# A change to a kernel

A Trainium2 kernel in raw Bass for eight cores. Each change is traced through the code before it is run; then its result is given, and at the end why.

## The inputs

From the reference program:

~~~python
kernel_name = 'mk_cond_resid_d2_seqx_r8_f7ff6c'
~~~

The reference program's inputs, by name, type and shape, before any split over the cores:

~~~text
x: float32 [128, 32, 512]
itok_B_78_3631: int32 [128]
itok_B_2_6: int32 [128]
L0_cond_log_dt: float32 [32]
L0_cond_C: float32 [32, 64, 2]
L0_cond_log_A_real: float32 [32, 64]
L0_cond_A_imag: float32 [32, 64]
L0_cond_D: float32 [32]
L1_cond_W_gate: float32 [1376, 512]
L1_cond_W_up: float32 [1376, 512]
L1_cond_W_down: float32 [512, 1376]
L1_cond_A_gate: float32 [1, 16, 16, 512]
L1_cond_B_gate: float32 [1, 16, 1376, 16]
L1_cond_A_up: float32 [1, 16, 16, 512]
L1_cond_B_up: float32 [1, 16, 1376, 16]
L1_cond_A_down: float32 [1, 16, 16, 1376]
L1_cond_B_down: float32 [1, 16, 512, 16]
~~~

## The kernel

This version passes the check below. Parts that the changes do not touch are left out, as marked.

~~~python
from contextlib import ExitStack
import concourse.bass as bass
from concourse import mybir
F32 = mybir.dt.float32
F16 = mybir.dt.float16
I32 = mybir.dt.int32
ALU = mybir.AluOpType
ACT = mybir.ActivationFunctionType
P = 128
CORES = 8
NB_ALL, NH, NL = 128, 32, 512
NB = NB_ALL // CORES
TOK = NB * NH
NST = 64
FF = 1376
R = 16
NAD = 16
KL = NL // P
FT = (FF + P - 1) // P
# ... lines 20 to 27 stand in the diff
KZ = 2 * CHUNK + NL
STRIP = KZ - CHUNK
# ... lines 30 to 35 stand in the diff
O_SCALE = S_ACT * S_W
assert S_T * S_W == 0.5 * G_SCALE and S_T2 * S_W == 0.5 * O_SCALE
TWO_PI = 6.283185307179586
# ... lines 39 to 42 left out
TURN = 6.283185
# ... lines 44 to 47 left out
EXP_C = [0.00139411, 0.00836917, 0.04166635, 0.16666505, 0.5, 1.0]
WP = 2 * KL * P
WD0 = 2 * KL * FF
# ... lines 51 to 57 stand in the diff
assert sorted(ORDER) == list(range(len(PIECES))) and len(SPLIT_AT) == FT
C_PAR, C_D = 0, 5 * NH
C_LAG = C_D + NH
C_LPOS = C_LAG + NE
C_TMASK = C_LPOS + XCOL
C_HPI = C_TMASK + GT
# ... lines 64 to 68 left out
N_SMALL = C_ID + P
# ... lines 70 to 72 left out
NEARLY = 3
BANKS = ((0, 1), (2, 3), (6, 7), (5, 4))
WARM = (28, 22)
AHEAD = 8
DOWN_BANK = (4, 0, 1, 2, 3)
def build(nc, small, ints, xr, xa, wall, a_tab, b_tab, ad_tab, bd_tab, out):
    ctx = ExitStack()
    with ctx:
        def sb(name, shape, dt):
            return ctx.enter_context(nc.sbuf_tensor(name, shape, dt))
        def sem(name):
            return ctx.enter_context(nc.semaphore(name))
        kd = nc.dram_tensor("kd", [NHG * 2, KZ * HG], F16, kind="Internal").ap()
        small_sb = sb("small_sb", [P, N_SMALL], F32)
        ints_sb = sb("ints_sb", [P, N_INT], I32)
        idx = sb("idx", [P, NIDX], I32)
# ... lines 89 to 108 stand in the diff
        XR = NH * 4 * NB * 2
        xr_hl = early[:, 0:2 * XR].rearrange("p (e h n) -> p e h n", e=2, h=NH)
        xr_h, xr_l = xr_hl[:, 0], xr_hl[:, 1]
        strips2 = early[:, 2 * XR:2 * XR + 2 * HG * STRIP].rearrange("p (s n h) -> p s n h", s=2, h=HG)
        strips_late = ad_hl[:].rearrange("p q m e b r -> p (q m e b r)")[:, 0:HG * STRIP]
        strips = [strips2[:, 0], strips2[:, 1], strips_late.rearrange("p (n h) -> p n h", h=HG), strips2[:, 0]]
        act = early[:, 0:2 * FT * TOK].rearrange("p (m e n) -> p m e n", m=FT, e=2)
# ... lines 116 to 141 stand in the diff
            c0[0] += n
            assert c0[0] <= 62 * NH
            return chain[:, c0[0] - n:c0[0]]
# ... lines 145 to 149 left out
        lpos = small_sb[:, C_LPOS:C_TMASK]
# ... lines 151 to 166 left out
        def term(x4, o, i):
            return x4[:, (2 * o + i) * NH:(2 * o + i + 1) * NH]
        ps = ctx.enter_context(nc.psum_tensor("ps", [P, 8, 512], F32))
        K_BANK = (0, 1, 2, 3)
        Y_BANK = (4, 5, 6, 4)
# ... lines 172 to 178 stand in the diff
        s_xa = [sem(f"x_in{g}") for g in range(NHG)]
        s_xr = [sem(f"xr_in{i}") for i in range(NHG)]
        s_w = [sem(f"w_in{i}") for i in range(NRAW)]
        s_gb = [sem(f"b_in{i}") for i in range(2)]
        s_idx, s_zero, s_issued = sem("idx_ready"), sem("zeros_ready"), sem("gather_issued")
        s_v, s_a = sem("vector_step"), sem("trig_ready")
        s_mag, s_exp = sem("decay_exponents_ready"), sem("decays_ready")
        s_theta, s_fac2 = sem("angles_ready"), sem("second_factors_ready")
        s_k, s_kh, s_kl = [sem(n) for n in ("kernels_summed", "kernel_high", "kernel_low")]
        s_kz = sem("kernel_zeros_stored")
        s_kw = [sem(f"kernel_stored{i}") for i in range(NHG)]
        s_strip = [sem(f"strips_in{i}") for i in range(NHG)]
        s_xrh, s_xrs, s_xrc = [sem(n) for n in ("xr_high", "xr_scaled", "xr_copied")]
        s_xrl, s_xrd = sem("xr_low"), sem("last_xr_low")
        s_y, s_ym, s_x1, s_xh, s_xl = [sem(n) for n in ("conv_done", "conv_masked", "x1_ready", "x1_high", "x1_low")]
# ... lines 194 to 211 stand in the diff
            n = PIECES[ORDER[i]][1]
            return wraw[:, i % NRAW, 0:n]
        def split_views(i):
# ... lines 215 to 220 left out
            return ORDER.index(piece) + 1
        def turned_a(i, half):
# ... lines 223 to 234 stand in the diff
        def strip_load(eng, g, e):
            src = bass.AP(kd.tensor, (g * 2 + e) * KZ * HG, [[HG, CHUNK], [1, STRIP * HG]])
            eng.dma_start(strips[g][e * CHUNK:(e + 1) * CHUNK].rearrange("p n h -> p (n h)"),
# ... lines 238 to 241 left out
        def _(dve):
            v = nc.vector
            at = V
            def op(name, ins):
                at[name] = len(at) + 1
                ins.then_inc(s_v, 1)
            def after(name):
                dve.wait_ge(s_v, at[name])
            def bc(x, m):
                return x.unsqueeze(2).to_broadcast([x.shape[0], x.shape[1], m])
            stt, ts, tt = v.scalar_tensor_tensor, v.tensor_scalar, v.tensor_tensor
            between = [
# ... lines 254 to 256 left out
                ("c10", lambda: ts(term(c4, 1, 0), c_b, -2.0, None, ALU.mult)),
                ("a_im2", lambda: tt(u3, a_im, a_im, ALU.mult)),
# ... lines 259 to 269 stand in the diff
                    if name == "c00":
                        dve.wait_ge(s_small, 16 * N_SMALL_DMA)
                    if name in needs:
# ... lines 273 to 412 left out
            def xr_copy(q):
                if q < NHG - 1:
                    dve.wait_ge(s_xrl, q + 1)
                else:
                    dve.wait_ge(s_xrd, 1)
                heads = slice(q * HG, (q + 1) * HG)
                v.tensor_copy(xr_hl[CHUNK:P, :, heads].rearrange("p e h n -> p e (h n)"),
                              xr_hl[0:CHUNK, :, heads].rearrange("p e h n -> p e (h n)")).then_inc(s_xrc, 1)
            def xr_low(q):
                dve.wait_ge(s_xrh, q + 1)
                heads = slice(q * HG, (q + 1) * HG)
                v.scalar_tensor_tensor(xr_l[0:CHUNK, heads].rearrange("p h n -> p (h n)"),
                                       xr_raw[:, q * XR // NHG:(q + 1) * XR // NHG], S_X,
                                       xr_h[0:CHUNK, heads].rearrange("p h n -> p (h n)"),
                                       ALU.mult, ALU.subtract).then_inc(s_xrd, 1)
# ... lines 428 to 438 left out
            xr_copy(1)
            def w_low(i):
# ... lines 441 to 457 stand in the diff
                    v.scalar_tensor_tensor(a_part(1, i, half), turned_a(i, half), S_W, a_part(0, i, half), ALU.mult,
# ... lines 459 to 522 stand in the diff
                v.scalar_tensor_tensor(bd_hl[:, 1], bd_raw, S_W, bd_hl[:, 0], ALU.mult, ALU.subtract).then_inc(s_bdl, 1)
            done = EARLY
            for m in range(FT):
                rows = slice(0, fsize(m))
# ... lines 527 to 530 left out
                v.scalar_tensor_tensor(af[rows, m % 2], ps[rows, BANKS[m % len(BANKS)][1], :], S_ACT / G_SCALE,
                                       sg[rows, m % 2], ALU.mult, ALU.mult).then_inc(s_af, 1)
                dve.wait_ge(s_acth, m + 1)
                v.tensor_tensor(act[rows, m, 1], af[rows, m % 2], act[rows, m, 0], ALU.subtract).then_inc(s_actl, 1)
                for _ in SPLIT_AT[m]:
                    w_low(done)
                    done += 1
                if m == 8:
# ... lines 539 to 553 stand in the diff
        @block.scalar
        def _(act_e):
            s = nc.scalar
            def xr_high(q):
                raw = xr_raw[:, q * XR // NHG:(q + 1) * XR // NHG]
                act_e.wait_ge(s_xr[q], 16)
                s.activation(xr_h[0:CHUNK, q * HG:(q + 1) * HG].rearrange("p h n -> p (h n)"), raw, ACT.Copy,
                             scale=S_X).then_inc(s_xrh, 1)
            def xr_scaled(q):
                raw = xr_raw[:, q * XR // NHG:(q + 1) * XR // NHG]
                act_e.wait_ge(s_xrh, q + 1)
                s.activation(raw, raw, ACT.Copy, scale=S_X).then_inc(s_xrs, 1)
            def w_high(i):
                hi, _ = split_views(i)
                p = ORDER[i]
                act_e.wait_ge(s_w[i % NRAW], 16 * (i // NRAW + 1))
# ... lines 570 to 576 stand in the diff
                s.activation(sin_t[i][:, :, FAC1], theta[i][:, :, FAC1], ACT.Sin, scale=-TURN).then_inc(s_a, 1)
                s.activation(sin_t[i][:, :, FAC2], theta[i][:, :, FAC2], ACT.Sin, bias=bias2,
                             scale=-TURN).then_inc(s_a, 1)
                act_e.wait_ge(s_v, V[f"size{i}"])
                s.activation(cos_t[i], turns[i][:, :, FAC1], ACT.Sin, bias=half_pi, scale=-TURN).then_inc(s_a, 1)
            def decays(i):
                act_e.wait_ge(s_mag, i + 1)
                s.activation(mag[i], mag[i], ACT.Exp).then_inc(s_exp, 1)
            def kernel_high(i):
                act_e.wait_ge(s_k, i + 1)
# ... lines 587 to 593 stand in the diff
            act_e.wait_ge(s_v, V["turn_step"])
            s.activation(sin1, th1, ACT.Sin, scale=-TURN).then_inc(s_a, 1)
            s.activation(cos1, ab1, ACT.Sin, bias=half_pi, scale=-TURN).then_inc(s_a, 1)
# ... lines 597 to 603 stand in the diff
            xr_high(2)
            sines(2)
            kernel_high(1)
            sines(3)
            act_e.wait_ge(s_kl, 2)
# ... lines 609 to 613 left out
            act_e.wait_ge(s_kl, 3)
            kernel_store(s, 2)
            kernel_high(3)
# ... lines 617 to 654 stand in the diff
                act_e.wait_ge(s_gu, m + 1)
                if m >= 2:
                    act_e.wait_ge(s_af, m - 1)
                s.activation(sg[rows, m % 2], ps[rows, BANKS[m % len(BANKS)][0], :], ACT.Silu,
                             scale=1 / G_SCALE).then_inc(s_sg, 1)
                act_e.wait_ge(s_af, m + 1)
                s.activation(act[rows, m, 0], af[rows, m % 2], ACT.Copy).then_inc(s_acth, 1)
# ... lines 662 to 664 left out
                if m == 4:
                    act_e.wait_ge(s_gad, 16 * NB)
                    for q in range(NGRP):
                        raw = ad_raw[:, q * G4:(q + 1) * G4]
                        s.activation(ad_hl[:, q, :, 0].rearrange("p m b r -> p b m r"),
                                     raw.rearrange("p b (m r) -> p b m r", r=R), ACT.Copy,
                                     scale=S_W).then_inc(s_adh, 1)
                        act_e.wait_ge(s_adh, q + 1)
                        s.activation(raw, raw, ACT.Copy, scale=S_W).then_inc(s_ads, 1)
                if m == 8:
                    act_e.wait_ge(s_gbd, 16 * NGRP)
# ... lines 676 to 682 stand in the diff
            def kernel_sum(i):
                pe.wait_ge(s_v, V[f"factors{i}"])
                pe.wait_ge(s_fac2, i + 1)
                for h in range(HG):
                    mm(ps[0:CA, K_BANK[i], h:HG * CC:HG], g1[i][:, h, :], fac2[i][:, h, :],
                       start=(h == 0), stop=False, skip_group_check=True)
                mm(ps[0:CA, K_BANK[i], 0:HG], onehot, d_row[:, i * HG:(i + 1) * HG],
# ... lines 690 to 696 stand in the diff
            def conv(g, heads=range(HG)):
                pe.wait_ge(s_xrc, g + 1)
                if g == 2:
                    pe.wait_ge(s_al, 2)
                if g == 3:
                    pe.wait_ge(s_x1, 1)
                pe.wait_ge(s_strip[g], 32)
                for hh in heads:
                    h = g * HG + hh
                    for o in range(-1, 2 * KL - 1):
# ... lines 707 to 719 stand in the diff
                f = fsize(m)
                pe.wait_ge(s_wl, split_count(m))
                if m >= len(BANKS):
                    pe.wait_ge(s_af, m - len(BANKS) + 1)
                for g in halves:
                    if BANKS[m % len(BANKS)][g] == T_BANK:
                        pe.wait_ge(s_tf, 1)
                    o = ps[0:f, BANKS[m % len(BANKS)][g], :]
# ... lines 728 to 734 stand in the diff
            def early_gate_up(m, hg):
                heads = slice(hg * HG, (hg + 1) * HG)
# ... lines 737 to 762 stand in the diff
                if i == 0:
                    pe.wait_ge(s_small, 16 * N_SMALL_DMA)
                else:
                    pe.wait_ge(s_kl, 2)
                for c in range(2 * KL):
                    k, g = c // 2, c % 2
                    bank = ps[:, A_BANK[i] + k // 2, :].rearrange("p (k q g n) -> p k q g n", k=2, q=2, g=2)
                    last = mm(bank[:, k % 2, :, g],
                              a_rows[:, i, g * NL + k * P:g * NL + (k + 1) * P], eye,
                              start=(c % 4 == 0), stop=(c % 4 == 3), skip_group_check=True)
                last.then_inc(s_at, 1)
# ... lines 774 to 789 left out
            pe.wait_ge(s_xl, NHG)
            for q in range(NGRP):
                for k in range(KL):
# ... lines 793 to 813 stand in the diff
                lora_up(m)
            def lora_down_in(m):
                kf = fsize(m)
                for q in range(NGRP):
# ... lines 818 to 839 stand in the diff
            for m in range(AHEAD):
                pe.wait_ge(s_actl, m + 1)
                lora_down_in(m)
            for k in range(2):
                pe.wait_ge(s_af, DOWN_AFTER[k] + 1)
                for m in range(AHEAD):
                    if k == 0:
                        pe.wait_ge(s_wl, split_count(FT + m * NL // WP))
                    down(k, m)
            for m in range(AHEAD, FT):
                pe.wait_ge(s_actl, m + 1)
                lora_down_in(m)
                pe.wait_ge(s_wl, split_count(FT + m * NL // WP))
# ... lines 853 to 857 left out
            pe.wait_ge(s_t2l, 1)
# ... lines 859 to 865 left out
        def _(sp):
            sp.dma_start(small_sb[:, C_PAR:C_D], small[:, C_PAR:C_D]).then_inc(s_par, 16)
            sp.dma_start(small_sb[:, C_D:], small[:, C_D:]).then_inc(s_small, 16)
            sp.dma_start(ints_sb[:], ints).then_inc(s_small, 16)
            def w_load(i):
                c, n = PIECES[ORDER[i]]
                if i >= NRAW:
                    sp.wait_ge(s_wl, i - NRAW + 1)
                sp.dma_start(raw_view(i), wall[:, c:c + n]).then_inc(s_w[i % NRAW], 16)
            for q in range(NHG):
                n = XR // NHG
                sp.dma_start(xr_raw[:, q * n:(q + 1) * n], xr[:, q * n:(q + 1) * n]).then_inc(s_xr[q], 16)
            sp.wait_ge(s_zero, 2)
            sp.dma_start(kd[:, 0:(P - 1) * HG], kd_zeros).then_inc(s_kz, 16)
# ... lines 880 to 891 stand in the diff
                strip_load(sp, i, 0)
                strip_load(sp, i, 1)
            x_load(2)
            sp.wait_ge(s_kw[NHG - 1], 16)
# ... lines 896 to 929 stand in the diff
            sp.wait_ge(s_out, 16 * (KL + 1))
        @block.gpsimd
        def _(pool):
            g = nc.gpsimd
            g.memset(zrow[:], 0.0).then_inc(s_zero, 1)
            g.memset(kd_zeros, 0.0).then_inc(s_zero, 1)
            pool.wait_ge(s_small, 16 * N_SMALL_DMA)
            adp, base = ints_sb[:, NB:NB + NIDX], ints_sb[:, NB + NIDX:]
            g.tensor_scalar(idx[:, 0:NB], adp[:, 0:NB], float(P), None, ALU.mult).then_inc(s_idx, 1)
            g.tensor_scalar(idx[:, NB:], adp[:, NB:], float(R), None, ALU.mult).then_inc(s_idx, 1)
            pool.wait_ge(s_idx, 2)
            g.tensor_tensor(idx[:], idx[:], base, ALU.add).then_inc(s_idx, 1)
            pool.wait_ge(s_idx, 3)
            gathers = [0]
            def gather(dst, tab, j, s):
                gathers[0] += 1
                g.indirect_dma_start(out=dst, out_offset=None, in_=tab,
                                     in_offset=bass.IndirectOffsetOnAxis(ap=idx[:, j:j + 1], axis=0),
                                     engine_sem=s_issued).then_inc(s, 16)
            def gathers_issued():
                pool.wait_ge(s_issued, gathers[0])
# ... lines 951 to 953 left out
            def exponents(i):
                g.tensor_tensor(mag[i], d_re[:, i * HG:(i + 1) * HG].unsqueeze(2).to_broadcast([P, HG, NE]),
                                lags.unsqueeze(1).to_broadcast([P, HG, NE]), ALU.mult).then_inc(s_mag, 1)
# ... lines 957 to 971 left out
            def xr_low(q):
# ... lines 973 to 975 left out
                g.tensor_tensor(xr_l[0:CHUNK, q * HG:(q + 1) * HG].rearrange("p h n -> p (h n)"), raw,
                                xr_h[0:CHUNK, q * HG:(q + 1) * HG].rearrange("p h n -> p (h n)"),
                                ALU.subtract).then_inc(s_xrl, 1)
# ... lines 979 to 982 left out
            second_factor(1)
            xr_low(1)
# ... lines 985 to 1005 stand in the diff
    import numpy as np
    import concourse.bacc as bacc
# ... lines 1008 to 1019 left out
    b_tab = np.concatenate([arr(b)[0].transpose(0, 2, 1).reshape(NAD * R, FF) for b in (L1_cond_B_gate, L1_cond_B_up)],
                           axis=1)
# ... lines 1022 to 1024 left out
    bd_tab = arr(L1_cond_B_down)[0].transpose(0, 2, 1).reshape(NAD * R, NL)
    c = arr(L0_cond_C)
    small = np.zeros((P, N_SMALL), np.float32)
    par = [np.broadcast_to(arr(L0_cond_log_dt), (NST, NH)), arr(L0_cond_log_A_real).T, arr(L0_cond_A_imag).T]
    for i, rows in enumerate((slice(0, NST), slice(NST, P))):
        small[rows, C_PAR:C_D] = np.concatenate(par + [c[:, :, i].T, c[:, :, 1 - i].T], axis=1)
    small[:, C_D:C_LAG] = arr(L0_cond_D)
# ... lines 1032 to 1038 stand in the diff
    small[:NST, C_QUARTER] = 0.25
    small[:, C_ONE] = 1.0
    small[:, C_ID:] = np.eye(P)
# ... lines 1042 to 1046 left out
    for core in range(CORES):
        mine = slice(core * NB, (core + 1) * NB)
        xb, ad = arr(x)[mine], adapter[mine]
        ints = np.zeros((P, N_INT), np.int32)
        ints[:, 0:NB] = length[mine]
        ints[:, NB:2 * NB] = ad
        ints[:, 2 * NB:2 * NB + 2] = ad.reshape(2, 8).T[rows // R]
# ... lines 1054 to 1060 stand in the diff
    nc = bacc.Bacc("TRN2", target_bir_lowering=False, num_devices=CORES)
    aps = {k: nc.dram_tensor(k, v.shape, mybir.dt.from_np(v.dtype), kind="ExternalInput").ap()
           for k, v in in_maps[0].items()}
# ... lines 1064 to 1067 stand in the diff
~~~

## The check

Each version is built for the chip and then run in the instruction-level simulator with its race detector on. The run must end, and the outputs must be finite and agree with the reference within bounds. A version can fail by a data race, a semaphore race, a deadlock, NaN or inf, wrong values, a read of memory that it has not written, or a refusal by the build. The simulator fills memory that was never written with NaN and refuses most reads of bytes that still belong to an earlier tile.

## Change 1, to the kernel above

~~~diff
--- before.py
+++ after.py
@@ -20,8 +20,6 @@
 G4 = 4
 NGRP = NB // G4
 GT = G4 * NH
-NPAIR = NB // 2
-PT = 2 * NH
 CA, CC = 16, 32
 NE = CA + CC
 CHUNK = 64
@@ -30,6 +28,9 @@
 HG = 8
 NHG = NH // HG
 XCOL = KL * NB
+A_RAW = 2 * 2 * NL
+N_TAB = NH * (5 * NE + 2 * CA) + A_RAW
+assert N_TAB >= NGRP * (FF + NL) + NB * (FF + P - 1) // P * R
 S_K, S_X, S_W, S_T, S_ACT, S_T2 = 256.0, 8.0, 256.0, 4.0, 4.0, 2.0
 G_SCALE = S_X * S_W
 Y_SCALE = S_K * S_X
@@ -51,7 +52,7 @@
 NW = WD0 + FT * NL
 PIECES = [(m * WP, min(WP, WD0 - m * WP)) for m in range(FT)]
 PIECES += [(c, min(WP, NW - c)) for c in range(WD0, NW, WP)]
-NRAW, NGU = 3, 4
+NRAW, NGU = 5, 4
 EARLY = 5
 SPLIT_AT = [[5], [6], [7], [8], [9], [10, 11], [12], [13], [14, 15], [16], []]
 ORDER = list(range(EARLY)) + [i for s in SPLIT_AT for i in s]
@@ -89,20 +90,19 @@
         wgu = sb("wgu", [P, NGU, 2, WP], F16)
         wd = sb("wd", [P, 2, FT * NL], F16)
         wraw = sb("wraw", [P, NRAW, WP], F32)
-        x1 = sb("x1", [P, NH, KL, NB], F32)
-        xs = sb("xs", [P, 2, KL, NB, NH], F16)
+        x1 = sb("x1", [P, NHG, KL, HG, NB], F32)
+        xs = sb("xs", [P, 2, KL, NH, NB], F16)
         a_hl = sb("a_hl", [P, 2, KL, NGRP, 2, G4, R], F16)
         ad_hl = sb("ad_hl", [P, NGRP, FT, 2, G4, R], F16)
-        bp = sb("bp", [P, NPAIR, 2, FF], F16)
+        tables = sb("tables", [P, N_TAB], F32)
         early = sb("early", [P, 2 * NH * 2 * 4 * NB + HG * 2 * STRIP], F16)
-        stage = sb("stage", [P, 2 * 2 * 2 * FF], F16)
-        mask = sb("mask", [P, XCOL], F32)
+        xr_raw = sb("xr_raw", [CHUNK, NH * 4 * NB * 2], F32)
+        mask = sb("mask", [P, KL, HG, NB], F32)
         lenf = sb("lenf", [P, NB], F32)
         tf = sb("tf", [P, NGRP, GT], F32)
-        th = sb("th", [P, NGRP, GT], F16)
-        tl = sb("tl", [P, NGRP, GT], F16)
-        tm = sb("tm", [P, 2, NPAIR, PT], F16)
-        zrow = sb("zrow", [P, 2, P], F16)
+        t_h = sb("t_h", [P, 2, NGRP, GT], F16)
+        t_l = sb("t_l", [P, 2, NGRP, GT], F16)
+        zrow = sb("zrow", [P, P], F16)
         khl = sb("khl", [CA, NHG, 2, CC, HG], F16)
         warm = sb("warm", [NH, 2], F32)
         chain = sb("chain", [P, 62 * NH], F32)
@@ -116,26 +116,24 @@
         o1 = 2 * FT * TOK
         sg = early[:, o1:o1 + 4 * TOK].bitcast(F32).rearrange("p (s n) -> p s n", s=2)
         kd_zeros = tf[0:2 * NHG].rearrange("p q n -> p (q n)").bitcast(F16)[:, 0:(P - 1) * HG]
-        xr_raw = stage[0:CHUNK, 0:2 * XR].bitcast(F32)
-        b_dense = stage[:, :].rearrange("p (s e f) -> p s e f", s=2, e=2)
-        ad_raw = stage[:, 0:2 * NB * FT * R].bitcast(F32).rearrange("p (b n) -> p b n", b=NB)
-        bd_raw = stage[:, 0:2 * NGRP * NL].bitcast(F32).rearrange("p (q n) -> p q n", q=NGRP)
+        bp = tables[:, 0:NGRP * FF].bitcast(F16).rearrange("p (q g f) -> p q g f", q=NGRP, g=2)
+        ad_raw = tables[:, NGRP * FF:NGRP * FF + NB * FT * R].rearrange("p (b n) -> p b n", b=NB)
+        bd_raw = tables[:, NGRP * FF + NB * FT * R:NGRP * (FF + NL) + NB * FT * R].rearrange("p (q n) -> p q n", q=NGRP)
+        th, tl = t_h[:, 0], t_h[:, 1]
         b_raw = [wd[:, e, 0:4 * FF].bitcast(F32) for e in range(2)]
         bd_hl = a_hl[:].rearrange("p e k q g b r -> p (e k q g b r)").rearrange("p (e q n) -> p e q n", e=2, q=NGRP)
-        out_sb = xs[:].rearrange("p e k b h -> p (e k b h)").bitcast(F32)
+        out_sb = xs[:].rearrange("p e k h b -> p (e k h b)").bitcast(F32)
         af = early[:, o1 + 4 * TOK:o1 + 8 * TOK].bitcast(F32).rearrange("p (s n) -> p s n", s=2) \
             if o1 + 8 * TOK <= 2 * XR + 2 * HG * STRIP else sb("af", [P, 2, TOK], F32)
-        kt = bp[:].rearrange("p j g f -> p (j g f)").bitcast(F32)
         kt0 = [0]
-        A_RAW = 2 * 2 * NL
         def table(n):
             kt0[0] += HG * n
-            assert kt0[0] <= NPAIR * FF - A_RAW
-            return kt[:, kt0[0] - HG * n:kt0[0]].rearrange("p (h n) -> p h n", h=HG)
+            assert kt0[0] <= N_TAB - A_RAW
+            return tables[:, kt0[0] - HG * n:kt0[0]].rearrange("p (h n) -> p h n", h=HG)
         theta, turns, sin_t, mag = [[table(NE) for _ in range(NHG)] for _ in range(4)]
         cos_t, g1, g2 = [[table(CA) for _ in range(NHG)] for _ in range(3)]
         fac2 = [table(CC) for _ in range(NHG)]
-        a_rows = kt[:, NPAIR * FF - A_RAW:].rearrange("p (i n) -> p i n", i=2)
+        a_rows = tables[:, N_TAB - A_RAW:].rearrange("p (i n) -> p i n", i=2)
         FAC1, FAC2 = slice(0, CA), slice(CA, NE)
         c0 = [0]
         def col(n=NH):
@@ -172,7 +170,7 @@
         A_BANK = (6, 0)
         DOWN_AFTER = [max(m for m in range(FT) if DOWN_BANK[k] in BANKS[m % len(BANKS)]) for k in range(2)]
         T_BANK, T2_BANK = 4, 5
-        HALVES = (range(NGRP // 2), range(NGRP // 2, NGRP))
+        HALVES = (slice(0, NHG // 2), slice(NHG // 2, NHG))
         T2_AFTER = max(m for m in range(FT) if T2_BANK in BANKS[m % len(BANKS)])
         s_par, s_small, s_gad, s_gbd = [sem(n) for n in ("parameters_in", "small_in", "ad_in", "bd_in")]
         s_ga = [sem(f"a_in{i}") for i in range(2)]
@@ -194,18 +192,15 @@
         s_wh, s_wl = sem("w_high"), sem("w_low")
         s_at, s_ah, s_al = [sem(n) for n in ("a_turned", "a_high", "a_low")]
         s_bh, s_bl = sem("b_high"), sem("b_low")
-        s_pkl = sem("b_low_paired")
-        s_pk = [sem(f"b_paired{i}") for i in range(2)]
         s_adh, s_ads, s_adl = [sem(n) for n in ("ad_high", "ad_scaled", "ad_low")]
         s_bdh, s_bdl = sem("bd_high"), sem("bd_low")
-        s_ta, s_tf, s_th, s_tl, s_tm = [sem(n) for n in ("t_summed", "t_masked", "t_high", "t_low", "t_paired")]
+        s_ta, s_tf, s_th, s_tl = [sem(n) for n in ("t_summed", "t_masked", "t_high", "t_low")]
         s_wu = sem("gate_up_weights_used")
         s_gu, s_sg, s_af = [sem(n) for n in ("gate_up_done", "silu_done", "gated_done")]
         s_acth, s_actl = sem("act_high"), sem("act_low")
         s_t2, s_t2f, s_t2h, s_t2l = [sem(n) for n in ("t2_summed", "t2_masked", "t2_high", "t2_low")]
         s_d, s_o, s_out = [sem(n) for n in ("down_done", "out_ready", "out_stored")]
         N_SMALL_DMA = 2
-        B_PACKS = (3 * 4, 2 * 4)
         def fsize(m):
             return min(P, FF - m * P)
         def raw_view(i):
@@ -223,12 +218,16 @@
             return ps[:, A_BANK[i] + half, :].rearrange("p (k n) -> p k n", k=2)
         def a_part(e, i, half):
             return a_hl[:, e, 2 * half:2 * half + 2, 2 * i:2 * i + 2].rearrange("p k q g b r -> p k (q g b r)")
-        def late_pair(blk, jq):
-            return (blk * 4 + jq + 1) * 2 * FF > 2 * (NPAIR * FF - A_RAW)
         def group_x1(g):
-            return x1[:, g * HG:(g + 1) * HG].rearrange("p h k b -> p (h k b)")
-        def group_xs(g, e, k):
-            return xs[:, e, k, :, g * HG:(g + 1) * HG].rearrange("p b h -> p h b")
+            return x1[:, g].rearrange("p k h b -> p k (h b)")
+        def group_xs(g, e):
+            return xs[:, e, :, g * HG:(g + 1) * HG].rearrange("p k h b -> p k (h b)")
+        def tokens(x):
+            return x.rearrange("p (h b) -> p h b", b=NB)
+        def adapters(x, q):
+            return tokens(x)[:, :, q * G4:(q + 1) * G4]
+        def b_rows(q):
+            return slice(CHUNK * (q % 2), CHUNK * (q % 2) + CHUNK)
         def kernel_store(eng, i):
             dst = bass.AP(kd.tensor, (i * 2 * KZ + P - 1) * HG, [[CC * HG, CA], [KZ * HG, 2], [1, CC * HG]])
             eng.dma_start(dst, khl[:, i].rearrange("a e c h -> a e (c h)")).then_inc(s_kw[i], 16)
@@ -259,11 +258,8 @@
                 ("c00", lambda: ts(term(c4, 0, 0), c_a, sign2, None, ALU.mult)),
                 ("lenf", lambda: v.tensor_copy(lenf[:], ints_sb[:, 0:NB])),
                 ("c11", lambda: ts(term(c4, 1, 1), term(c4, 0, 0), -1.0, None, ALU.mult)),
-                ("mask", lambda: tt(mask[:].rearrange("p (k b) -> p k b", k=KL),
-                                    lenf[:].unsqueeze(1).to_broadcast([P, KL, NB]),
-                                    lpos.rearrange("p (k b) -> p k b", k=KL), ALU.is_gt)),
             ]
-            needs = {"c11": "c00", "mask": "lenf"}
+            needs = {"c11": "c00"}
             def fill():
                 if between:
                     name, emit = between.pop(0)
@@ -441,17 +437,13 @@
                 hi, lo = split_views(i)
                 dve.wait_ge(s_wh, i + 1)
                 v.scalar_tensor_tensor(lo, raw_view(i), S_W, hi, ALU.mult, ALU.subtract).then_inc(s_wl, 1)
-            def b_low(i, half):
+            def b_low(q, half):
+                r = b_rows(q)
+                o = b_rows(q + 1)
                 cols = slice(half * FF, (half + 1) * FF)
-                dve.wait_ge(s_bh, i + 1)
-                v.scalar_tensor_tensor(b_dense[:, i, 1, cols], b_raw[i][:, cols], S_W, b_dense[:, i, 0, cols],
-                                       ALU.mult, ALU.subtract).then_inc(s_bl, 1)
-            def pair_b_low(jq):
-                dve.wait_ge(s_bl, 4)
-                if late_pair(1, jq):
-                    dve.wait_ge(s_at, 2)
-                v.tensor_copy(bp[64:96, 4 + jq].rearrange("p g f -> p (g f)"),
-                              b_dense[32 * jq:32 * jq + 32, 1, 1, :]).then_inc(s_pkl, 1)
+                dve.wait_ge(s_bh, q + 1)
+                v.scalar_tensor_tensor(bp[o, q, half], b_raw[q // 2][r, cols], S_W, bp[r, q, half], ALU.mult,
+                                       ALU.subtract).then_inc(s_bl, 1)
             def a_low(i):
                 for half in range(2):
                     dve.wait_ge(s_ah, 2 * i + half + 1)
@@ -459,64 +451,61 @@
                                            ALU.subtract).then_inc(s_al, 1)
             def conv_add(g):
                 ym = tf[:].rearrange("p q n -> p (q n)")
-                ym_h = ym.rearrange("p (h n) -> p h n", h=HG)
-                mask_h = mask[:].unsqueeze(1).to_broadcast([P, HG, XCOL])
                 dve.wait_ge(s_y, g + 1)
                 if g:
                     dve.wait_ge(s_x1, g)
-                v.scalar_tensor_tensor(ym_h, ps[:, Y_BANK[g], :].rearrange("p (h n) -> p h n", h=HG), 1 / Y_SCALE,
-                                       mask_h, ALU.mult, ALU.mult).then_inc(s_ym, 1)
+                v.scalar_tensor_tensor(ym, ps[:, Y_BANK[g], :], 1 / Y_SCALE, mask[:].rearrange("p k h b -> p (k h b)"),
+                                       ALU.mult, ALU.mult).then_inc(s_ym, 1)
                 dve.wait_ge(s_ym, g + 1)
                 dve.wait_ge(s_xa[g], 16)
-                v.tensor_tensor(group_x1(g), group_x1(g), ym, ALU.add).then_inc(s_x1, 1)
+                flat = x1[:, g].rearrange("p k h b -> p (k h b)")
+                v.tensor_tensor(flat, flat, ym, ALU.add).then_inc(s_x1, 1)
             def x1_low(g):
                 dve.wait_ge(s_xh, g + 1)
-                for k in range(KL):
-                    last = v.scalar_tensor_tensor(group_xs(g, 1, k), x1[:, g * HG:(g + 1) * HG, k, :], S_X,
-                                                  group_xs(g, 0, k), ALU.mult, ALU.subtract)
-                last.then_inc(s_xl, 1)
+                v.scalar_tensor_tensor(group_xs(g, 1), group_x1(g), S_X, group_xs(g, 0), ALU.mult,
+                                       ALU.subtract).then_inc(s_xl, 1)
             w_low(0)
             kernel_low(3)
             xr_low(3)
             a_low(0)
+            op("mask", tt(mask[:], lenf[:].unsqueeze(1).unsqueeze(1).to_broadcast([P, KL, HG, NB]),
+                          lpos.rearrange("p (k b) -> p k b", k=KL).unsqueeze(2).to_broadcast([P, KL, HG, NB]),
+                          ALU.is_gt))
+            after("mask")
             conv_add(0)
             xr_copy(2)
             a_low(1)
             x1_low(0)
             w_low(1)
+            xr_copy(3)
             conv_add(1)
-            xr_copy(3)
+            b_low(0, 0)
             x1_low(1)
-            b_low(0, 0)
+            b_low(0, 1)
+            b_low(1, 0)
             conv_add(2)
-            b_low(0, 1)
+            b_low(1, 1)
             x1_low(2)
             w_low(2)
             conv_add(3)
-            b_low(1, 0)
+            b_low(2, 0)
             x1_low(3)
-            b_low(1, 1)
+            b_low(2, 1)
             w_low(3)
-            for jq in range(2):
-                pair_b_low(jq)
+            b_low(3, 0)
             def masked(bank, scale, ready, done):
                 dve.wait_ge(ready, 1)
                 v.scalar_tensor_tensor(tf[:], ps[:, bank, :].rearrange("p (q n) -> p q n", q=NGRP), scale,
                                        tmask.unsqueeze(1).to_broadcast([P, NGRP, GT]), ALU.mult,
                                        ALU.mult).then_inc(done, 1)
             masked(T_BANK, S_T / G_SCALE, s_ta, s_tf)
-            pair_b_low(2)
-            dve.wait_ge(s_th, 1)
-            def t_rows(r0, t):
-                for i in range(4):
-                    g, ph = i // 2, i % 2
-                    v.tensor_copy(tm[r0:r0 + 32, g].rearrange("p (q h) c -> p q h c", h=2)[:, :, ph, :],
-                                  t[32 * i:32 * i + 32, :, PT * ph:PT * ph + PT]).then_inc(s_tm, 1)
-            v.tensor_tensor(tl[:], tf[:], th[:], ALU.subtract).then_inc(s_tl, 1)
-            t_rows(64, th)
-            dve.wait_ge(s_tl, 1)
-            t_rows(32, tl)
-            pair_b_low(3)
+            for g in range(2):
+                rows = slice(CHUNK * g, CHUNK * g + CHUNK)
+                dve.wait_ge(s_th, g + 1)
+                for odd in range(2):
+                    v.tensor_tensor(t_l[b_rows(odd), g, odd::2], tf[rows, odd::2], t_h[rows, g, odd::2],
+                                    ALU.subtract).then_inc(s_tl, 1)
+            b_low(3, 1)
             w_low(EARLY - 1)
             def bd_low():
                 dve.wait_ge(s_bdh, 1)
@@ -539,15 +528,16 @@
                     bd_low()
             masked(T2_BANK, S_T2 / O_SCALE, s_t2, s_t2f)
             dve.wait_ge(s_t2h, 1)
-            v.tensor_tensor(tl[:], tf[:], th[:], ALU.subtract).then_inc(s_t2l, 1)
+            v.tensor_tensor(tl, tf[:], th, ALU.subtract).then_inc(s_t2l, 1)
             def result(k, groups, bank):
-                b = slice(groups[0] * G4, (groups[-1] + 1) * G4)
-                v.scalar_tensor_tensor(out_sb[:, k * TOK:(k + 1) * TOK].rearrange("p (b h) -> p b h", b=NB)[:, b],
-                                       ps[:, bank, :].rearrange("p (b h) -> p b h", b=NB)[:, b], 1 / O_SCALE,
-                                       x1[:, :, k, b].rearrange("p h b -> p b h"), ALU.mult, ALU.add).then_inc(s_o, 1)
+                cols = slice(groups.start * HG * NB, groups.stop * HG * NB)
+                v.scalar_tensor_tensor(out_sb[:, k * TOK:(k + 1) * TOK][:, cols].rearrange("p (g n) -> p g n", n=HG * NB),
+                                       ps[:, bank, cols].rearrange("p (g n) -> p g n", n=HG * NB), 1 / O_SCALE,
+                                       x1[:, groups, k].rearrange("p g h b -> p g (h b)"), ALU.mult,
+                                       ALU.add).then_inc(s_o, 1)
             for k in range(KL - 1):
                 dve.wait_ge(s_d, k + 1)
-                result(k, range(NGRP), DOWN_BANK[k])
+                result(k, slice(0, NHG), DOWN_BANK[k])
             for i, groups in enumerate(HALVES):
                 dve.wait_ge(s_d, KL + i)
                 result(KL - 1, groups, DOWN_BANK[KL - 1 + i])
@@ -570,7 +560,7 @@
                 if NGU <= p < FT:
                     act_e.wait_ge(s_wu, p - NGU + 1)
                 if p == FT:
-                    act_e.wait_ge(s_bl, 4)
+                    act_e.wait_ge(s_bl, 2 * NGRP)
                 s.activation(hi, raw_view(i), ACT.Copy, scale=S_W).then_inc(s_wh, 1)
             def sines(i):
                 act_e.wait_ge(s_v, V[f"turn{i}"])
@@ -587,7 +577,7 @@
                 s.activation(khl[:, i, 0].rearrange("a c h -> a (c h)"), ps[0:CA, K_BANK[i], 0:HG * CC], ACT.Copy,
                              scale=S_K).then_inc(s_kh, 1)
             act_e.wait_ge(s_zero, 1)
-            s.activation(warm[:, 0:1], zrow[0:NH, 0, 0:1], ACT.Sin)
+            s.activation(warm[:, 0:1], zrow[0:NH, 0:1], ACT.Sin)
             xr_high(0)
             xr_scaled(0)
             xr_high(1)
@@ -597,7 +587,7 @@
             sines(0)
             for i in range(NHG):
                 decays(i)
-            s.activation(warm[:, 1:2], zrow[0:NH, 0, 0:1], ACT.Sin)
+            s.activation(warm[:, 1:2], zrow[0:NH, 0:1], ACT.Sin)
             kernel_high(0)
             xr_scaled(1)
             sines(1)
@@ -617,38 +607,37 @@
             w_high(1)
             act_e.wait_ge(s_kl, 4)
             kernel_store(s, 3)
-            def b_high(i):
-                act_e.wait_ge(s_gb[i], 16)
-                s.activation(b_dense[:, i, 0], b_raw[i], ACT.Copy, scale=S_W).then_inc(s_bh, 1)
+            def b_high(q):
+                r = b_rows(q)
+                act_e.wait_ge(s_gb[q // 2], 16)
+                s.activation(bp[r, q].rearrange("p g f -> p (g f)"), b_raw[q // 2][r], ACT.Copy,
+                             scale=S_W).then_inc(s_bh, 1)
             def a_high(i):
                 act_e.wait_ge(s_at, i + 1)
                 for half in range(2):
                     s.activation(a_part(0, i, half), turned_a(i, half), ACT.Copy, scale=S_W).then_inc(s_ah, 1)
             def x1_high(g):
                 act_e.wait_ge(s_x1, g + 1)
-                for k in range(KL):
-                    last = s.activation(group_xs(g, 0, k), x1[:, g * HG:(g + 1) * HG, k, :], ACT.Copy, scale=S_X)
-                last.then_inc(s_xh, 1)
+                s.activation(group_xs(g, 0), group_x1(g), ACT.Copy, scale=S_X).then_inc(s_xh, 1)
             for i in range(2):
                 a_high(i)
             x1_high(0)
-            act_e.wait_ge(s_xrl, NHG - 1)
-            act_e.wait_ge(s_xrd, 1)
+            act_e.wait_ge(s_k, NHG)
             b_high(0)
             x1_high(1)
             b_high(1)
             x1_high(2)
             w_high(2)
+            b_high(2)
             x1_high(3)
+            b_high(3)
             w_high(EARLY - 2)
             w_high(EARLY - 1)
             act_e.wait_ge(s_tf, 1)
-            s.activation(th[:], tf[:], ACT.Copy).then_inc(s_th, 1)
-            act_e.wait_ge(s_th, 1)
-            for i in range(4):
-                g, ph = i // 2, i % 2
-                s.activation(tm[0:32, g].rearrange("p (q h) c -> p q h c", h=2)[:, :, ph, :],
-                             th[32 * i:32 * i + 32, :, PT * ph:PT * ph + PT], ACT.Copy).then_inc(s_tm, 1)
+            for other in range(2):
+                for g in range(2):
+                    rows = slice(CHUNK * g, CHUNK * g + CHUNK)
+                    s.activation(t_h[b_rows(g + other), g], tf[rows], ACT.Copy).then_inc(s_th, 1)
             done = EARLY
             for m in range(FT):
                 rows = slice(0, fsize(m))
@@ -676,7 +665,7 @@
                     act_e.wait_ge(s_ta, 1)
                     s.activation(bd_hl[:, 0], bd_raw, ACT.Copy, scale=S_W).then_inc(s_bdh, 1)
             act_e.wait_ge(s_t2f, 1)
-            s.activation(th[:], tf[:], ACT.Copy).then_inc(s_t2h, 1)
+            s.activation(th, tf[:], ACT.Copy).then_inc(s_t2h, 1)
         @block.tensor
         def _(pe):
             mm = nc.tensor.matmul
@@ -690,7 +679,7 @@
                    start=False, stop=True, skip_group_check=True).then_inc(s_k, 1)
             def warm_up(n):
                 for _ in range(n):
-                    mm(ps[:, T2_BANK, 0:P], zrow[:, 0, :], zrow[:, 0, :], start=True, stop=True)
+                    mm(ps[:, T2_BANK, 0:P], zrow[:], zrow[:], start=True, stop=True)
             for i in range(2):
                 kernel_sum(i)
                 warm_up(WARM[i])
@@ -707,13 +696,13 @@
                         k0 = (o + 1) // 2
                         par = o % 2
                         ncol = NB * (KL - k0)
-                        cols = slice(NB * k0, NB * k0 + ncol)
                         t = strips[g][:, CHUNK * (o + 1):CHUNK * (o + 1) + P, hh]
                         xc = slice(par * XCOL, par * XCOL + ncol)
                         first, final = o == -1, o == 2 * KL - 2
-                        y = ps[:, Y_BANK[g], :].rearrange("p (h n) -> p h n", h=HG)[:, hh, cols]
-                        mm(y, t, xr_h[:, h, xc], start=first, stop=False, skip_group_check=True)
-                        last = mm(y, t, xr_l[:, h, xc], start=False, stop=final, skip_group_check=True)
+                        y = ps[:, Y_BANK[g], :].rearrange("p (k h b) -> p k h b", k=KL, h=HG)[:, k0:, hh, :]
+                        mm(y, t, xr_h[:, h, xc].rearrange("p (k b) -> p k b", b=NB), start=first, stop=False, skip_group_check=True)
+                        last = mm(y, t, xr_l[:, h, xc].rearrange("p (k b) -> p k b", b=NB), start=False, stop=final,
+                                  skip_group_check=True)
                 if hh == HG - 1:
                     last.then_inc(s_y, 1)
             def gate_up(m, halves=range(2), passes=PASSES):
@@ -728,7 +717,7 @@
                     for we, xe in passes:
                         for k in range(KL):
                             c = (g * KL + k) * f
-                            last = mm(o, wgu[:, m % NGU, we, c:c + f], xs[:, xe, k].rearrange("p b h -> p (b h)"),
+                            last = mm(o, wgu[:, m % NGU, we, c:c + f], xs[:, xe, k].rearrange("p h b -> p (h b)"),
                                       start=(k == 0 and we == 0 and xe == 0), stop=False)
                 if 1 in halves and PASSES[-1] in passes:
                     last.then_inc(s_wu, 1)
@@ -737,26 +726,28 @@
                 pe.wait_ge(s_wl, split_count(m))
                 pe.wait_ge(s_xl, hg + 1)
                 for g in range(2):
-                    o = ps[:, BANKS[m][g], :].rearrange("p (b h) -> p b h", b=NB)[:, :, heads]
+                    o = ps[:, BANKS[m][g], heads.start * NB:heads.stop * NB]
                     for we, xe in PASSES:
                         for k in range(KL):
                             c = (g * KL + k) * P
-                            last = mm(o, wgu[:, m, we, c:c + P], xs[:, xe, k, :, heads],
+                            last = mm(o, wgu[:, m, we, c:c + P], xs[:, xe, k, heads].rearrange("p h b -> p (h b)"),
                                       start=(hg == 0 and k == 0 and we == 0 and xe == 0), stop=False,
                                       skip_group_check=True)
                 if hg == NHG - 1:
                     last.then_inc(s_wu, 1)
-            def pairs_ready(blk):
-                pe.wait_ge(s_pk[blk], 16 * B_PACKS[blk])
-                if blk:
-                    pe.wait_ge(s_pkl, 4)
-            def lora_up(m, pairs=range(NPAIR)):
+            def b_ready(end):
+                pe.wait_ge(s_bl, 2 * end)
+            def lora_up(m, groups=range(NGRP)):
                 f = fsize(m)
                 for g in range(2):
-                    for j in pairs:
-                        last = mm(ps[0:f, BANKS[m % len(BANKS)][g], j * PT:(j + 1) * PT], bp[0:96, j, g, m * P:m * P + f],
-                                  tm[0:96, g, j, :], start=False, stop=(j == NPAIR - 1), skip_group_check=(m < NEARLY))
-                if NPAIR - 1 in pairs:
+                    for q in groups:
+                        o = adapters(ps[0:f, BANKS[m % len(BANKS)][g], :], q)
+                        r = b_rows(q)
+                        mm(o, bp[:, q, g, m * P:m * P + f], t_h[:, g, q].rearrange("p (h b) -> p h b", b=G4),
+                           start=False, stop=False, skip_group_check=True)
+                        last = mm(o, bp[r, q, g, m * P:m * P + f], t_l[r, g, q].rearrange("p (h b) -> p h b", b=G4),
+                                  start=False, stop=(q == NGRP - 1), skip_group_check=True)
+                if NGRP - 1 in groups:
                     last.then_inc(s_gu, 1)
             def turn_a(i):
                 pe.wait_ge(s_ga[i], 16)
@@ -793,21 +784,22 @@
                     for ae, xe in PASSES:
                         last = mm(ps[:, T_BANK, q * GT:(q + 1) * GT],
                                   a_hl[:, ae, k, q].rearrange("p g b r -> p (g b r)"),
-                                  xs[:, xe, k, q * G4:(q + 1) * G4, :].rearrange("p b h -> p (b h)"),
+                                  xs[:, xe, k, :, q * G4:(q + 1) * G4],
                                   start=(k == 0 and ae == 0 and xe == 0), stop=(k == KL - 1 and xe == 1))
             last.then_inc(s_ta, 1)
             early_gate_up(2, 3)
             gate_up(NEARLY, range(1))
-            pe.wait_ge(s_tm, 12)
-            pairs_ready(0)
+            pe.wait_ge(s_th, 4)
+            pe.wait_ge(s_tl, 4)
+            b_ready(2)
             for m in range(NEARLY):
-                lora_up(m, range(NPAIR // 2))
+                lora_up(m, range(2))
             gate_up(NEARLY, range(1, 2), PASSES[:-1])
-            pairs_ready(1)
-            lora_up(0, range(NPAIR // 2, NPAIR))
+            b_ready(NGRP)
+            lora_up(0, range(2, NGRP))
             gate_up(NEARLY, range(1, 2), PASSES[-1:])
             for m in range(1, NEARLY):
-                lora_up(m, range(NPAIR // 2, NPAIR))
+                lora_up(m, range(2, NGRP))
             lora_up(NEARLY)
             for m in range(NEARLY + 1, FT):
                 gate_up(m)
@@ -818,22 +810,25 @@
                     cols = slice(q * GT, (q + 1) * GT)
                     for e in range(2):
                         last = mm(ps[:, T2_BANK, cols], ad_hl[0:kf, q, m].rearrange("p e b r -> p (e b r)"),
-                                  act[0:kf, m, e, cols], start=(m == 0 and q == 0 and e == 0),
+                                  adapters(act[0:kf, m, e], q), start=(m == 0 and q == 0 and e == 0),
                                   stop=(m == FT - 1 and q == NGRP - 1 and e == 1), skip_group_check=True)
                 if m == FT - 1:
                     last.then_inc(s_t2, 1)
-            def down(k, m, groups=range(NGRP), bank=None):
+            def down(k, m, groups=slice(0, NHG), bank=None):
                 kf = fsize(m)
                 w = slice(m * NL + k * P, m * NL + (k + 1) * P)
-                cols = slice(groups[0] * GT, (groups[-1] + 1) * GT)
+                cols = slice(groups.start * HG * NB, groups.stop * HG * NB)
                 for we, ae in PASSES:
                     mm(ps[:, bank or DOWN_BANK[k], cols], wd[0:kf, we, w], act[0:kf, m, ae, cols],
                        start=(m == 0 and we == 0 and ae == 0), stop=False)
-            def lora_down_out(k, groups=range(NGRP), bank=None):
-                for q in groups:
+            def lora_down_out(k, groups=slice(0, NHG), bank=None):
+                heads = slice(groups.start * HG, groups.stop * HG)
+                for q in range(NGRP):
+                    o = adapters(ps[:, bank or DOWN_BANK[k], :], q)[:, heads]
                     for be, t in ((0, th), (0, tl), (1, th)):
-                        last = mm(ps[:, bank or DOWN_BANK[k], q * GT:(q + 1) * GT], bd_hl[:, be, q, k * P:(k + 1) * P],
-                                  t[:, q, :], start=False, stop=(be == 1 and q == groups[-1]))
+                        last = mm(o, bd_hl[:, be, q, k * P:(k + 1) * P],
+                                  t[:, q].rearrange("p (h b) -> p h b", b=G4)[:, heads], start=False,
+                                  stop=(be == 1 and q == NGRP - 1))
                 last.then_inc(s_d, 1)
             pe.wait_ge(s_adl, NGRP)
             pe.wait_ge(s_af, T2_AFTER + 1)
@@ -880,12 +875,14 @@
             w_load(0)
             def x_load(g):
                 n = HG * XCOL
-                sp.dma_start(group_x1(g), xa[:, g * n:(g + 1) * n]).then_inc(s_xa[g], 16)
+                sp.dma_start(x1[:, g].rearrange("p k h b -> p (k h b)"),
+                             xa[:, g * n:(g + 1) * n]).then_inc(s_xa[g], 16)
             for g in range(2):
                 x_load(g)
             sp.wait_ge(s_kl, 1)
             kernel_store(sp, 0)
             w_load(1)
+            w_load(2)
             sp.wait_ge(s_kz, 16)
             for i in range(NHG - 1):
                 sp.wait_ge(s_kw[i], 16)
@@ -896,34 +893,16 @@
             sp.wait_ge(s_y, 1)
             for e in range(2):
                 strip_load(sp, NHG - 1, e)
-            w_load(2)
             x_load(3)
-            def pair_b(blk, jq, copies):
-                if late_pair(blk, jq):
-                    sp.wait_ge(s_at, 2)
-                rows = slice(32 * jq, 32 * jq + 32)
-                for r0, e in copies:
-                    sp.dma_start(bp[r0:r0 + 32, blk * 4 + jq].rearrange("p g f -> p (g f)"),
-                                 b_dense[rows, blk, e, :]).then_inc(s_pk[blk], 16)
-            high, low = ((0, 0), (32, 0)), ((64, 1),)
-            sp.wait_ge(s_k, NHG)
             w_load(3)
-            sp.wait_ge(s_bh, 2)
-            for jq in range(4):
-                pair_b(0, jq, high)
             w_load(4)
-            sp.wait_ge(s_bl, 2)
-            for jq in range(4):
-                pair_b(0, jq, low)
-            for jq in range(4):
-                pair_b(1, jq, high)
             for i in range(EARLY, len(PIECES)):
                 w_load(i)
             for k in range(KL - 1):
                 sp.wait_ge(s_o, k + 1)
                 sp.dma_start(out[k], out_sb[:, k * TOK:(k + 1) * TOK]).then_inc(s_out, 16)
             for i, groups in enumerate(HALVES):
-                cols = slice(groups[0] * GT, (groups[-1] + 1) * GT)
+                cols = slice(groups.start * HG * NB, groups.stop * HG * NB)
                 sp.wait_ge(s_o, KL + i)
                 sp.dma_start(out[KL - 1, :, cols],
                              out_sb[:, (KL - 1) * TOK:KL * TOK][:, cols]).then_inc(s_out, 16)
@@ -985,21 +964,18 @@
             second_factor(2)
             second_factor(3)
             xr_low(2)
-            for i in range(2):
-                pool.wait_ge(s_pk[i], 16 * B_PACKS[i])
-            pool.wait_ge(s_pkl, 4)
+            pool.wait_ge(s_xl, NHG)
+            pool.wait_ge(s_at, 2)
             for b in range(NB):
                 gather(ad_raw[:, b], ad_tab, b, s_gad)
+            for q in range(NGRP):
+                gather(bd_raw[:, q], bd_tab, NB + 2 + q, s_gbd)
             gathers_issued()
             for q in range(NGRP):
                 pool.wait_ge(s_ads, q + 1)
                 g.tensor_tensor(ad_hl[:, q, :, 1].rearrange("p m b r -> p b m r"),
                                 ad_raw[:, q * G4:(q + 1) * G4].rearrange("p b (m r) -> p b m r", r=R),
                                 ad_hl[:, q, :, 0].rearrange("p m b r -> p b m r"), ALU.subtract).then_inc(s_adl, 1)
-            pool.wait_ge(s_adl, NGRP)
-            for q in range(NGRP):
-                gather(bd_raw[:, q], bd_tab, NB + 2 + q, s_gbd)
-            gathers_issued()
 def kernel(x, itok_B_78_3631, itok_B_2_6, L0_cond_log_dt, L0_cond_C, L0_cond_log_A_real, L0_cond_A_imag, L0_cond_D,
            L1_cond_W_gate, L1_cond_W_up, L1_cond_W_down, L1_cond_A_gate, L1_cond_B_gate, L1_cond_A_up,
            L1_cond_B_up, L1_cond_A_down, L1_cond_B_down):
@@ -1032,7 +1008,7 @@
     rows = np.arange(P)
     small[:, C_LAG:C_LPOS] = np.concatenate([CC * np.arange(CA), np.arange(CC)])
     small[:, C_LPOS:C_TMASK] = (rows[:, None] + P * np.arange(KL)).repeat(NB, axis=1)
-    small[:, C_TMASK:C_HPI] = (rows % CHUNK // R)[:, None] == np.arange(GT) // NH
+    small[:, C_TMASK:C_HPI] = (rows % CHUNK // R)[:, None] == np.arange(GT) % G4
     small[:, C_HPI] = TWO_PI / 4
     small[:NST, C_BIAS2] = TWO_PI / 4
     small[:, C_SIGN] = np.where(rows < NST, 2.0, -2.0)
@@ -1054,7 +1030,7 @@
         ints[:, 2 * NB + 2:NB + NIDX] = ad.reshape(NGRP, G4).T[rows % CHUNK // R]
         ints[:, NB + NIDX:] = base
         xr = xb.reshape(NB, NH, KL, 2, CHUNK)[..., ::-1].transpose(4, 1, 3, 2, 0).reshape(CHUNK, -1)
-        xa = xb.reshape(NB, NH, KL, P).transpose(3, 1, 2, 0).reshape(P, -1)
+        xa = xb.reshape(NB, NHG, HG, KL, P).transpose(4, 1, 3, 2, 0).reshape(P, -1)
         arrays = {"small": small, "ints": ints, "xr": xr, "xa": xa, "wall": wall, "a_tab": a_tab,
                   "b_tab": b_tab, "ad_tab": ad_tab, "bd_tab": bd_tab}
         in_maps.append({k: np.ascontiguousarray(v) for k, v in arrays.items()})
@@ -1064,4 +1040,4 @@
     y = nc.dram_tensor("y", (KL, P, TOK), F32, kind="ExternalOutput").ap()
     build(nc, out=y, **aps)
     r = run_bass_kernel_spmd(nc, in_maps, core_ids=list(range(CORES)))
-    return np.concatenate([r.results[i]["y"].reshape(NL, NB, NH).transpose(1, 2, 0) for i in range(CORES)], axis=0)
+    return np.concatenate([r.results[i]["y"].reshape(NL, NH, NB).transpose(2, 1, 0) for i in range(CORES)], axis=0)
~~~

### Trace

1. Hunks in order.
 - Constants: `NPAIR`, `PT` go; `A_RAW`, `N_TAB` and an assert come; `NRAW` 3 to 5.
 - Buffers: `x1` [g,k,h,b]; `xs` [e,k,h,b]; `tables` replaces `bp`; `xr_raw` leaves `stage`; `mask` grows; `t_h`, `t_l` replace `th`, `tl`, `tm`; `zrow` shrinks.
 - Views: `bp`, `ad_raw`, `bd_raw`, kernel tables, `a_rows` in `tables`.
 - `HALVES` become head slices; `s_pk`, `s_pkl`, `s_tm` go; new helpers.
 - DVE: `mask` moved, `b_low` per group, flat `conv_add`, `t_l` writes, `result`.
 - ACT: `b_high(q)`, guard `s_k`, four `t_h` copies, `s_bl` threshold 8.
 - PE: conv output order, `early_gate_up`, `lora_up` with K=128 and K=64, T and T2 operands, down slices.
 - SP: pair copies go, raw loads move. Pool: new guards, `bd_raw` gathers early.
 - Host: `C_TMASK`, `xa`, output transpose.

2. Does SBUF still fit? Bytes per partition: wgu 16384, wd 22528, wraw 5·1024·4 = 20480, x1 8192, xs 8192, a_hl 8192, ad_hl 11264, tables 10752·4 = 43008, early 17408·2 = 34816, xr_raw 16384, mask 2048, lenf 64, tf 2048, t_h 2048, t_l 2048, zrow 256, khl 4096, warm 8, chain 7936. Sum 209992. `N_SMALL` has unseen lines; about 580 words gives 2320, ints about 240, idx about 88. Total near 212640, near 212700 with padding to 32. The Trainium skill's page "SBUF — State Buffer" leaves about 208 KiB, about 212,800. Only about 100 bytes remain. It fits on what is printed, but with little room. `af` stays a view: 15360 <= 17408.

3. Table arithmetic. Kernel tables take 32·(4·48 + 3·16 + 32) = 8704 words, equal to `N_TAB - A_RAW`. The assert evaluates 16·1503//128·16 = 2992, plus 7552, giving 10544 <= 10752. `bp` covers 0..5504, `ad_raw` 5504..8320, `bd_raw` 8320..10368, `a_rows` 8704..10752.

4. Can `b_high(0)` overwrite theta, turns, sines or mag while they are read? ACT has `act_e.wait_ge(s_k, NHG)`. PE reaches s_k = 4 after `wait_ge(s_v, V["factors3"])` and `wait_ge(s_fac2, 4)`, so the producers that consumed those tables are behind it. `b_low` inherits this through `wait_ge(s_bh, q + 1)`. `bp` does not meet `a_rows`. The removed waits on s_xrl and s_xrd guarded `xr_raw` inside `stage`; it now has its own bytes.

5. Can the Pool gathers land on live bytes? `pool.wait_ge(s_xl, NHG)` needs x1_low(3), hence ACT's x1_high(3), which stands after the s_k wait: mag, g1, g2 and fac2 are dead. `bd_raw` overlays `a_rows`, and `wait_ge(s_at, 2)` follows both turns by PE. `bp`'s later low writes are disjoint from 5504 upward. bd_hl overlays a_hl, but its write keeps `act_e.wait_ge(s_ta, 1)`. Consumers wait for 16·16 and 16·4, the full sums.

6. B values. Gather 0 holds samples 0..7 at 16 rows each, so group q is rows 64·(q%2) of `b_raw[q // 2]`. q=0: high in bp[0:64,0], low in bp[64:128,0]. q=1: high in 64:128, low in 0:64. q=3: `b_raw[1][64:128]`. DVE's two SBUF inputs both start in the quadrant of r. s_bl ends at 8; `w_high` for p=11 waits `2 * NGRP` = 8, which protects `wd` beneath `b_raw`.

7. T values. T rows are g·64 + b·16 + r; columns h·4 + b. The host mask `np.arange(GT) % G4` matches. ACT writes t_h[0:64,0], t_h[64:128,1], then t_h[64:128,0], t_h[0:64,1]. DVE waits s_th 1 then 2, reading t_h[rows,g] from the first pair. Low parts: q even into rows 0:64, q odd into 64:128, each from tf[rows]. In `lora_up`, full K gives hi·th + lo·th, and bp[r]·t_l[r] gives hi·tl. PE waits s_th 4 and s_tl 4. All T bytes read are written.

8. Do K=64 matmuls of q=0 (rows 0..63) and q=1 (rows 64..127) collide in one bank? The page "PSUM — Partial Sum Buffer" warns of different row tiles in a bank. Between any two K=64 matmuls stands a K=128 one using every row group, and matmuls start and complete in program order. No unlike row tiles are adjacent.

9. Convolution. y is [k0:, hh, :] of (k h b); o=-1 has par 1, k0=0, 64 columns and start; o=0 k0=0; o=6 k0=3, 16 columns; operands are both reshaped to k,b. A new head's start clears only bits, and finished heads are not accumulated again. The mask is ordered k,h,b as well. Its inputs: lenf was issued with an s_v increment much earlier, and DVE waits on later s_v names in unseen lines; `after("mask")` closes the read. The mask operand has three free dimensions.

10. Does a 2D output with a 3D moving operand build in T and T2? `turn_a` already writes a [128,2,64] output from the 2D `eye`, and element counts agree: 32·4 = 128. Both walk h, then b. T2 rows (e b r) match bd rows, duplicated per 64.

11. early_gate_up: columns hg·128..; hg=0 starts, and later groups find clear bits and overwrite, then add. `lora_up` adapters(·,q) picks b = 4q..4q+3 of each head, as t_h does.

12. Deadlock check. ACT: x1_high(1), b_high(1), x1_high(2), w_high(2), b_high(2), x1_high(3), b_high(3), w_high(3), w_high(4). DVE: conv_add(1), b_low(0,0), x1_low(1), b_low(0,1), b_low(1,0), conv_add(2), b_low(1,1), x1_low(2), w_low(2), conv_add(3), b_low(2,0), x1_low(3). Each DVE wait on ACT is on an item before the next item that needs DVE. w_high(4) waits s_wu 1 from early_gate_up(0,3), fed by x1_low(3). b_low(3,1) needs only s_bh 4; `b_ready(NGRP)` comes after s_tl 4 on PE, and DVE does not wait on PE between.

13. Raw ring. Loads 0..4 use five slots; w_load(5) waits s_wl 1, w_load(16) waits 12; w_high(16) waits s_w[1] at 64, the fourth load of that slot. Consistent.

14. Tail. th = t_h[:,0] is rewritten after s_t2f; s_t2 follows every lora_up in PE order, and PE had waited s_tl. Half slices are 0:256 and 256:512 for down, lora_down_out, result and store alike. `out_sb` over `xs` is written after s_d. Host `reshape(NL, NH, NB).transpose(2, 1, 0)` matches h,b; xa's transpose gives P,g,k,h,b. The half-calls at 853-865 are left out.

15. Weighing: nothing traced fails. The riskiest new access is `b_high(0)` into `tables`, closed by `act_e.wait_ge(s_k, NHG)`. The residual doubt is the space margin of about a hundred bytes and omitted lines. The forecast is a pass.

Verdict before the run: it passes the check (chance of passing: 83 in 100).

### Result

The version failed with a data race.

~~~text
PsumBankConflict: PSUM bank conflict (core 0): PE WRITE(ps) and the earlier PE WRITE(ps) both use PSUM bank 0, partitions 0-31, and nothing orders them: the earlier instruction is PE instruction #964 and engine PE is only synchronized with PE instructions through #926. PSUM collision: two Tensor Engine matmuls from different row tiles (stationary operands at SBUF partitions 0 and 64, tiling mode 64x128) write the same PSUM bank quadrant (partitions 0-127 and 0-127) without ordering. The PE array runs different row tiles of one tiling mode concurrently; on trn2 this is NRT error 1004 (PSUM_COLLISION) at 4 or more fp32 columns per matmul and silently wrong sums at 1-2 columns.
Prior Instruction I-1641 :  PE Matmult out=[dt.float32@ps_set:[[4096, 128], [16, 32], [1, 4]]] in=[dt.float16@t_l_set:[[1024, 64], [1, 128]], dt.float16@tables_set:[[21504, 64], [1, 128]]] start_tensor_calc=False stop_tensor_calc=False tile_size=(64, 128) tile_position=(0, 0) 
Current Instruction I-1643 :  PE Matmult out=[dt.float32@ps_set+4:[[4096, 128], [16, 32], [1, 4]]] in=[dt.float16@t_l_set+65664:[[1024, 64], [1, 128]], dt.float16@tables_set+1379008:[[21504, 64], [1, 128]]] start_tensor_calc=False stop_tensor_calc=False tile_size=(64, 128) tile_position=(64, 0) 
~~~

## Trying a fix

The earlier write is `lora_up(0)` with q=0, g=0: rows 0-63, `tile_position=(0, 0)`. The later one is q=1: `t_l_set+65664` is 64*1024+128, output `+4` is `G4`, tile `(64, 0)`. Both write bank 0, all partitions. Only the K=128 matmul of q=1 stands between, and it is no ordering: PE is synchronized only through #926, before #964. Step 8 took queue order for enough. The change's `bp[r, ...]` and `t_l[r, ...]` operands set this off; every q, both g and every m repeat it. The repair here is to keep one row tile. With zeros in the unused 64 rows of `t_l`, a K=128 matmul gives hi·tl + lo·0. Waits between row tiles would be needed at every alternation; zeros cure all in one place.

~~~diff
--- before.py
+++ after.py
@@ -499,4 +499,7 @@
                                        tmask.unsqueeze(1).to_broadcast([P, NGRP, GT]), ALU.mult,
                                        ALU.mult).then_inc(done, 1)
+            for g in range(2):
+                for odd in range(2):
+                    v.memset(t_l[b_rows(odd + 1), g, odd::2], 0.0).then_inc(s_tl, 1)
             masked(T_BANK, S_T / G_SCALE, s_ta, s_tf)
             for g in range(2):
@@ -743,8 +746,7 @@
                     for q in groups:
                         o = adapters(ps[0:f, BANKS[m % len(BANKS)][g], :], q)
-                        r = b_rows(q)
                         mm(o, bp[:, q, g, m * P:m * P + f], t_h[:, g, q].rearrange("p (h b) -> p h b", b=G4),
                            start=False, stop=False, skip_group_check=True)
-                        last = mm(o, bp[r, q, g, m * P:m * P + f], t_l[r, g, q].rearrange("p (h b) -> p h b", b=G4),
+                        last = mm(o, bp[:, q, g, m * P:m * P + f], t_l[:, g, q].rearrange("p (h b) -> p h b", b=G4),
                                   start=False, stop=(q == NGRP - 1), skip_group_check=True)
                 if NGRP - 1 in groups:
@@ -791,5 +793,5 @@
             gate_up(NEARLY, range(1))
             pe.wait_ge(s_th, 4)
-            pe.wait_ge(s_tl, 4)
+            pe.wait_ge(s_tl, 8)
             b_ready(2)
             for m in range(NEARLY):
~~~

Both products of `lora_up` now span all 128 rows, so no two row tiles remain in it. The four memsets and four subtractions cover `t_l` without overlap, `s_tl` reaches 8, and PE waits for it. The later rewrite of `tl` follows these reads through `s_t2`. No space is added. What remains is a fault in the tail, which the first run may not have reached: the strided down outputs, the early `bd_raw` gathers or the half stores. Chance of passing: 82 in 100.

The patched version stopped with an error in the simulator.

~~~text
RuntimeError: Attempt to read from psum tensor ps but that data is in the middle of an accumulation group. 
~~~

### A second try, on top of the first

The first try's fault is gone: no bank conflict is reported, and another that it hid now shows. The message names `ps` and an open accumulation group, but no bank, reader or instruction. From `NEARLY` on, `gate_up(m)` opens both banks by `start=` with no `skip_group_check`, so its group is a checked one. Before the change, `lora_up` closed it with `skip_group_check=(m < NEARLY)`, False there. The change wrote `skip_group_check=True` for every m, so the closing matmul is likely left out of the group's bookkeeping, and the group is still open when ACT reads the gate bank for `sg`. For m < `NEARLY`, `early_gate_up` opens with the flag True, which matches. The repair here gives both `lora_up` matmuls the opener's mode; the other printed openers and closers already agree.

~~~diff
--- before.py
+++ after.py
@@ -747,7 +747,7 @@
                         o = adapters(ps[0:f, BANKS[m % len(BANKS)][g], :], q)
                         mm(o, bp[:, q, g, m * P:m * P + f], t_h[:, g, q].rearrange("p (h b) -> p h b", b=G4),
-                           start=False, stop=False, skip_group_check=True)
+                           start=False, stop=False, skip_group_check=(m < NEARLY))
                         last = mm(o, bp[:, q, g, m * P:m * P + f], t_l[:, g, q].rearrange("p (h b) -> p h b", b=G4),
-                                  start=False, stop=(q == NGRP - 1), skip_group_check=True)
+                                  start=False, stop=(q == NGRP - 1), skip_group_check=(m < NEARLY))
                 if NGRP - 1 in groups:
                     last.then_inc(s_gu, 1)
~~~

The checked group of each later m is now closed by a checked matmul, as in the passing kernel, where a stop on the last columns alone closed a group over all 512. The flag alters no data or count. The new risk is that the group check meets strided outputs here for the first time and may refuse them; `lora_down_out` has the same form and could fail likewise. A wrong value in the tail is also possible. Chance of passing: 70 in 100.

The patched version passed the check.

The run confirms both repairs together: the zeroed halves of `t_l` leave one row tile in `lora_up`, and the restored `skip_group_check=(m < NEARLY)` ends the open-group error. Which read raised that error no run shows, and the patched version was not run on a chip. The bank fault is cured by the first patch. The second patch only brings the simulator's group check into line: the matmuls, their order and their start and stop flags are the same with or without it. Given up are the 64-row low products, at the price of four DVE memsets. The printed code shows no other place to mend.

## Why change 1 failed

By the message and the page "PSUM — Partial Sum Buffer" of the Trainium skill, different row tiles may not write one bank and quadrant together. The replaced `bp[0:96, j, ...]` always started at row 0, which protected these lines. The runs bear out a second rule: close an accumulation group in the check mode that opened it. Harm on a chip is unclear, since a K=128 matmul stood between the row tiles.

The trace in hindsight. Step 8 went wrong. It raised this exact collision, then closed it with "Between any two K=64 matmuls stands a K=128 one using every row group, and matmuls start and complete in program order". Order of starts and ends does not by itself stop overlap: the page "TensorE: Matmul & The Clock Gate" has tiles in different row groups starting about 4 ns apart and running together. That a full-height matmul orders the tiles around it was assumed.

The printed code was enough: `r = b_rows(q)` as the contraction rows, one bank for all q, and no wait inside `lora_up`.

The trace also never compared the check flags. `gate_up(m)` opens its group without `skip_group_check`, while the change closed it with `skip_group_check=True` for every m. The removed line with `(m < NEARLY)` stood in the diff.

The doubt in step 15 was put on space and omitted lines instead of on these two points. The sum 209992 in step 2, the table sizes in step 3 and the ring counts in step 13 hold on a recount.

To carry over. When a change makes matmuls contract over fewer than 128 rows at alternating start partitions, check whether two such row tiles of one tiling mode write one PSUM bank quadrant with no wait or explicit drain between them. Do not count queue order or a full-height matmul in between as that ordering. When the matmul that closes an accumulation group is rewritten, compare its `skip_group_check` with that of the matmul that opens the group.
